# A change to a kernel

A Trainium2 kernel in raw Bass. Each change is traced through the code before it is run; then its result is given, and at the end why.

## The kernel

This version passes the check below. Parts that the changes do not touch are left out, as marked.

~~~python
import concourse.bass as bass
from concourse import mybir
from contextlib import ExitStack
def xattn_moe_kernel(nc, x, ctx, mask, Ws, W, w, b, Wcw, bcw, Wcb, bcb, gate_w, gate_b, w1, b1, w2, b2, out):
    fp32 = mybir.dt.float32
    i32 = mybir.dt.int32
    u32 = mybir.dt.uint32
    f32r = mybir.dt.float32r
    ALU = mybir.AluOpType
    ACT = mybir.ActivationFunctionType
    X = mybir.AxisListType.X
    ds = bass.ds
    P = 128
    B, S, D = x.shape
    T = ctx.shape[1]
    E, _, FF = w1.shape
    DC = D // P
    NI = S // P
    NF = FF // P
    TOK = B * S
    CAP = -(-5 * TOK // (4 * E))
    NS = CAP // P
    assert NS * P == CAP and NF % 8 == 0 and B % 2 == 0
    G = 4
    NG = -(-T // G)
    TP = NG * G
    HB_ = B // 2
    EPS = 1e-5
    NEG = 1e30
    BIG = 1.0e6
    MAGIC = 1597463007.0
    PAY = D + 4
    QF = 2
# ... lines 34 to 39 left out
    with st:
        def sb(name, shape, dt=fp32):
            return st.enter_context(nc.sbuf_tensor(name, shape, dt))
        def sem(name):
            return st.enter_context(nc.semaphore(name))
        def phase():
            return st.enter_context(ExitStack())
        def part(stack, name, shape, dt=fp32):
# ... lines 48 to 55 stand in the diff
        ones = sb("ones", [P, P])
        onesel = sb("onesel", [P, G, G])
        wsel = sb("wsel", [P, G, G])
        w_col = sb("w_col", [P, DC])
        b_col = sb("b_col", [P, DC])
# ... lines 61 to 67 stand in the diff
        active = sb("active", [T, B])
        kpos = sb("kpos", [T, 4, B])
# ... lines 70 to 73 left out
        counts = sb("counts", [1, 4, B])
        ctl = sb("ctl", [1, 2, B], i32)
# ... lines 76 to 86 stand in the diff
        ws_in = sb("ws_in", [P, 2, NI])
# ... lines 88 to 93 stand in the diff
        top = sb("top", [P, 2, NI])
        psum_e = sb("psum_e", [P, NI])
        run = sb("run", [P, NI + 1, E])
        cume = sb("cume", [P, 2, NI, E])
        pos = sb("pos", [P, 4, NI])
        out_idx = sb("out_idx", [P, NS], u32)
        load_n = sb("load_n", [1, 3, E])
# ... lines 101 to 117 stand in the diff
        perm = part(prelude, "perm", [T, B, T])
        wc_wide = part(prelude, "wc_wide", [P, 2, DC, P])
# ... lines 120 to 137 stand in the diff
        b2wide = part(experts, "b2wide", [P, 2, D])
        relu_out = part(experts, "relu_out", [P, QF, CAP])
# ... lines 140 to 143 left out
        w2h = [part(experts, f"w2h{k}", [P, QF, D], f32r) for k in (0, 1)]
        w2l = [part(experts, f"w2l{k}", [P, QF, D], f32r) for k in (0, 1)]
# ... lines 146 to 152 stand in the diff
        bankY = PS[:, 0:NS, :]
# ... lines 154 to 169 stand in the diff
        s_xn = sem("xn_ready")
        s_afull = sem("bankA_filled")
        s_afree = sem("bankA_read")
# ... lines 173 to 179 left out
        s_zs = sem("scores_shifted")
        s_exp = sem("exp_done")
# ... lines 182 to 189 stand in the diff
        s_cnt = sem("expert_counts_ready")
        s_slot = sem("slots_ready")
        s_store = [sem(f"x2_stored_{k}") for k in (0, 1)]
# ... lines 193 to 213 left out
        s_dn = sem("unit_added_to_output")
        s_u = sem("residual_rows_ready")
# ... lines 216 to 230 stand in the diff
            engine.wait_ge(semaphore, value)
# ... lines 232 to 262 stand in the diff
                sp.dma_start(b2wide[:, ds(e % 2, 1), :].rearrange("p k d -> p (k d)"),
                             b2[ds(e, 1), :].broadcast_to([P, D])).then_inc(s_b2, 16)
# ... lines 265 to 270 stand in the diff
                    sp.wait_ge(s_w1l, j + 1)
                    load_w1(e_to, i_to, k)
                    if rows:
                        sp.wait_ge(s_yr, e * NS + 1)
                        load_rows(e + 1)
                    sp.wait_ge(s_w2l, j + 1)
# ... lines 277 to 288 left out
            for k in (0, 1):
                sp.wait_ge(s_store[k], HB_ * 16 + 16)
            sp.wait_ge(s_yo, E * NS * 16)
            sp.wait_ge(s_blank, 16)
        @block.gpsimd
        def _(pool):
            pool.memset(ones[:, :], 1.0).then_inc(s_const, 1)
            pool.memset(ident[:, :], 0.0).then_inc(s_const, 1)
            pool.memset(blank[:, :], 0.0).then_inc(s_const, 1)
            pool.memset(onesel[:, :, :], 0.0).then_inc(s_const, 1)
            pool.memset(txtT[:, :, :, T:TP], 0.0).then_inc(s_const, 1)
# ... lines 300 to 315 left out
            pool.affine_select(out=ident[:, :], in_=ident[:, :], compare_op=ALU.not_equal, fill=1.0,
                               base=0, pattern=[[-1, P]], channel_multiplier=1).then_inc(s_const, 1)
            pool.affine_select(out=triu[:, :], in_=ones[:, :], compare_op=ALU.is_ge, fill=0.0,
                               base=0, pattern=[[1, P]], channel_multiplier=-1).then_inc(s_const, 1)
            pool.affine_select(out=onesel[:, :, :], in_=onesel[:, :, :], compare_op=ALU.not_equal, fill=1.0,
                               base=0, pattern=[[1, G], [-1, G]], channel_multiplier=0).then_inc(s_const, 1)
            pool.memset(blank[:, PAY - 1:PAY], BIG).then_inc(s_const, 1)
            pool.wait_ge(s_const, 17)
            pool.dma_start(buf.rearrange("(s p) d -> p s d", p=P),
                           blank[:, None, :].broadcast_to([P, E * NS, PAY])).then_inc(s_blank, 16)
            pool.sem_inc(s_payfree, 2)
            for k in (0, 1):
                pool.sem_inc(s_store[k], 16)
            pool.sem_inc(s_yfree, 1)
            pool.wait_ge(s_blank, 16)
            def batch(bb, k):
                wait_apart(pool, s_slot, bb + 1)
                for i in range(NI):
                    pool.indirect_dma_start(buf, bass.IndirectOffsetOnAxis(ap=slot_idx[k][:, i:i + 1], axis=0),
                                            pay[k][:, i, :], None, bounds_check=E * CAP - 1,
                                            oob_is_err=False).then_inc(s_scat, 16)
                pool.wait_ge(s_scat, (bb + 1) * NI * 16)
                pool.sem_inc(s_payfree, 1)
# ... lines 339 to 341 left out
            for k in (0, 1):
                pool.wait_ge(s_store[k], HB_ * 16 + 16)
# ... lines 344 to 352 left out
        def _(act):
            act.dma_start(gw_rows[:, :], gate_w).then_inc(s_ldw, 16)
            act.dma_start(b1rows[:, :], b1.rearrange("e (f p) -> (e f) p", p=P)).then_inc(s_ldw, 16)
            act.dma_start(w_col[:, :], w.rearrange("(c p) o -> p (c o)", p=P),
                          allow_slow_non_contiguous=True).then_inc(s_ldw, 16)
            act.dma_start(b_col[:, :], b.rearrange("o (c p) -> p (o c)", p=P),
                          allow_slow_non_contiguous=True).then_inc(s_ldw, 16)
            act.dma_start(wc_col[:, 0, :], Wcw.rearrange("o (c p) -> p (o c)", p=P),
                          allow_slow_non_contiguous=True).then_inc(s_ldw, 16)
            act.dma_start(wc_col[:, 1, :], Wcb.rearrange("o (c p) -> p (o c)", p=P),
                          allow_slow_non_contiguous=True).then_inc(s_ldw, 16)
            act.dma_start(bc_col[:, 0:1], bcw.rearrange("(a o) -> a o", a=1).broadcast_to([P, 1])).then_inc(s_ldw, 16)
            act.dma_start(bc_col[:, 1:2], bcb.rearrange("(a o) -> a o", a=1).broadcast_to([P, 1])).then_inc(s_ldw, 16)
            act.dma_start(gb_row[:, :], gate_b.rearrange("(a o) -> a o", a=1).broadcast_to([P, E])).then_inc(s_ldw, 16)
            f = 0
            def filled():
# ... lines 369 to 442 stand in the diff
                act.wait_ge(s_up, HP * j + HP)
                act.activation(w1h[k][:, :, :], w1s[k][:, :, :], ACT.Copy).then_inc(s_w1h, 1)
            def w2_high(j, k, n):
                act.wait_ge(s_w2[k], (n + 1) * 16)
                act.wait_ge(s_dn, j + 1)
                act.activation(w2h[k][:, :, :], w2s[k][:, :, :], ACT.Copy).then_inc(s_w2h, 1)
            def hidden(j):
                for m in range(HP):
                    act.wait_ge(s_hl, HP * j + m + 1)
                    wait_apart(act, s_up, HP * (j + 2) + m + 1)
                    for f in ([m] if m < QF else range(QF)):
                        src, cols = (bankH[f], slice(0, WIDE)) if m < QF else                             (bankH4[:, f * P:(f + 1) * P], slice(WIDE, CAP))
                        ins = act.activation(relu_out[:, f, cols], src, ACT.Relu, bias=b1T[:, ds(j * QF + f, 1)])
                    ins.then_inc(s_hf, 1)
            def x_high(fill, e, s, bank):
                act.wait_ge(s_xf, fill + 1)
                act.activation(xh[:, ds(e % 2, 1), :, ds(s * P, P)].rearrange("p k c n -> p (k c) n"),
                               bankH[bank].rearrange("p (c n) -> p c n", c=DC), ACT.Copy).then_inc(s_xh, 1)
# ... lines 461 to 505 left out
        def _(dve):
            def wait(engine, semaphore, value):
                engine.wait_ge(semaphore, value)
            class Chain:
                def __init__(self, semaphore, base):
                    self.semaphore, self.base, self.n = semaphore, base, 0
                def link(self, ins, apart=False):
                    self.n += 1
                    ins.then_inc(self.semaphore, 1)
                    (wait_apart if apart else wait)(dve, self.semaphore, self.base + self.n)
# ... lines 516 to 518 left out
            dve.sem_inc(s_up, 2 * HP)
            dve.sem_inc(s_hf, HP)
# ... lines 521 to 527 stand in the diff
            dve.wait_ge(s_preA2, 1)
            cnt_cum, cnt_all = bankT[0:T, 0:B], bankT[:, B:2 * B]
# ... lines 530 to 550 left out
            dve.nop().then_inc(s_ctl, 1)
            pre.link(dve.memset(bankT, 0.0))
            dve.wait_ge(s_ldw, 9 * 16)
            for m in (0, 1):
# ... lines 555 to 592 stand in the diff
                with dve.Fori(0, n) as g:
                    kk = k0 + g
                    for t in range(G):
                        dve.wait_ge(s_h, kk * G + t + 1)
                        dve.wait_ge(s_hfree, kk * G + t + 3)
                        chain = Chain(s_gch, kk * 2 * G + 2 * t)
# ... lines 599 to 602 left out
                        dve.scalar_tensor_tensor(part, h_ring[:, t, 3, :], w_col[:, 3:4], part,
                                                 ALU.mult, ALU.add).then_inc(s_sum, 1)
                    dve.wait_ge(s_hfree, kk * G + G + G)
                    dve.wait_ge(s_row, kk + 1)
# ... lines 607 to 614 stand in the diff
                    return r[:, ds(bb, 1), :].broadcast_to([P, NI, T])
                ep.link(dve.tensor_tensor(z[:, :, :], rT, key_row(bias_row), ALU.add))
# ... lines 617 to 622 stand in the diff
                ep.link(dve.tensor_tensor(pw[:, 1, :, :], prob[:, :, :], key_row(cb_row), ALU.mult))
                dve.reciprocal(rden[:, :], nd[:, 0, :])
# ... lines 625 to 657 stand in the diff
                ep.link(dve.tensor_tensor(eq[:, :, :], lg[:, :, :], top_wide, ALU.is_equal))
                ep.link(dve.tensor_tensor(eq[:, :, :], eq[:, :, :], erev[:, None, :].broadcast_to([P, NI, E]), ALU.mult))
# ... lines 660 to 671 stand in the diff
                ep.link(dve.tensor_tensor(cume[:, 0, :, :], cnt, run[:, 0:NI, :], ALU.add))
                ep.link(dve.tensor_tensor(cume[:, 0, :, :], cume[:, 0, :, :], onehot[:, :, :], ALU.mult))
                ep.link(dve.tensor_tensor(cume[:, 1, :, :], onehot[:, :, :],
                                          ebase[:, None, :].broadcast_to([P, NI, E]), ALU.mult))
                ep.link(dve.tensor_reduce(pos[:, 0:2, :], cume[:, :, :, :], X, ALU.add))
# ... lines 677 to 691 stand in the diff
                                       tile_edge[:, :, :], ALU.is_gt))
            fin.link(dve.tensor_reduce(load_n[:, 1, :], past_tile[:, :, :], X, ALU.add))
# ... lines 694 to 706 left out
            def hidden(j, k):
                for m in range(HP):
                    part_of = (slice(None), m, slice(0, WIDE)) if m < QF else (slice(None), slice(None), slice(WIDE, CAP))
                    src, high, low = relu_out[part_of], hh[k][part_of], hl[k][part_of]
                    dve.wait_ge(s_dn, j + 1)
                    dve.wait_ge(s_hf, HP * (j + 1) + m + 1)
                    dve.tensor_copy(high, src).then_inc(s_hh, 1)
                    dve.wait_ge(s_hh, HP * j + m + 1)
                    dve.tensor_tensor(low, src, high.bitcast(fp32), ALU.subtract).then_inc(s_hl, 1)
            def x_rows(fill, e, s, b):
# ... lines 717 to 721 left out
                dve.tensor_scalar(hx[b][:, :], tile(0, D), tile(D, D + 1), tile(D + 1, D + 2),
                                  ALU.subtract, ALU.mult).then_inc(s_hx, 1)
            def x_low(fill, e, s, bank):
                dve.wait_ge(s_xh, fill + 1)
                cols = [q[:, ds(e % 2, 1), :, ds(s * P, P)].rearrange("p k c n -> p (k c) n") for q in (xh, xl)]
                dve.tensor_tensor(cols[1], bankH[bank].rearrange("p (c n) -> p c n", c=DC), cols[0].bitcast(fp32),
                                  ALU.subtract).then_inc(s_xl, 1)
# ... lines 729 to 737 left out
            def finish(e):
# ... lines 739 to 741 left out
                for s in range(NS):
                    dve.scalar_tensor_tensor(y_out[:, s, :], bankY[:, s, :], rows[:, s, D + 2:D + 3], y_out[:, s, :],
                                             ALU.mult, ALU.add).then_inc(s_yr, 1)
# ... lines 745 to 783 left out
        def _(pe):
            pe.wait_ge(s_const, 17)
# ... lines 786 to 792 stand in the diff
                nonlocal f
# ... lines 794 to 800 stand in the diff
                    ins = pe.matmul(bk[:, c * T:(c + 1) * T], ctx_sb[:, n, c * P:(c + 1) * P], perm[:, n, :],
                                    start=True, stop=True)
                ins.then_inc(s_preA, 1)
            for hf in (0, 1):
                bk = bank()
# ... lines 806 to 808 left out
                ins.then_inc(s_preA, 1)
# ... lines 810 to 812 left out
            pe.wait_ge(s_preF, B)
            for m in (0, 1):
                for hf in (0, 1):
                    bk = bank()
                    for c in range(DC):
# ... lines 818 to 823 stand in the diff
                    for c in range(DC):
                        ins = pe.matmul(bk[:, 0:HB_ * T], Ws_sb[:, c, c2 * P:(c2 + 1) * P], keys(c, hf),
# ... lines 826 to 859 stand in the diff
                k0 = pe.value_load(ctl[0:1, 1, ds(bb, 1)], min_val=0, max_val=B * NG)
                with pe.Fori(0, n) as g:
                    kk = k0 + g
                    pe.wait_ge(s_rfree, kk + 1)
                    bk = bankR[:, ds(kk % 2, 1), :].rearrange("p a f -> p (a f)")
                    for t in range(G):
                        wait_apart(pe, s_h, kk * G + t + 1)
                        pe.matmul(bk, wsel[:, t, :], h_ring[:, t, 0, :], start=(t == 0), stop=False)
                        wait_apart(pe, s_sum, kk * G + t + 1)
                        pe.matmul(bk, onesel[:, t, :], partial[:, t % 2, :], start=False,
                                  stop=(t == G - 1)).then_inc(s_hfree, 1)
                    wait_apart(pe, s_rfree, kk + 3)
                    for i in range(NI):
# ... lines 873 to 904 stand in the diff
                    emit(NW - 1)
# ... lines 906 to 958 left out
            def expert(e, last):
                n = pe.value_load(tiles_ctl[0:1, ds(e, 1)], min_val=1, max_val=NS)
                base = (e + 1) * len(FILLS)
# ... lines 962 to 1003 left out
~~~

## The check

Each version is built for the chip and then run in the instruction-level simulator with its race detector on. The run must end, and the outputs must be finite and agree with the reference within bounds. A version can fail by a data race, a semaphore race, a deadlock, NaN or inf, wrong values, a read of memory that it has not written, or a refusal by the build. The simulator fills memory that was never written with NaN and refuses most reads of bytes that still belong to an earlier tile.

## Change 1, to the kernel above

~~~diff
--- before.py
+++ after.py
@@ -48,8 +48,6 @@
             return stack.enter_context(nc.sbuf_tensor(name, shape, dt))[(slice(None),) * len(shape)]
         b1T = sb("b1T", [P, E * NF])
         tiles_ctl = sb("tiles_ctl", [1, E], i32)
-        w1s = [sb(f"w1s{k}", [P, DC, QF * P]) for k in (0, 1)]
-        w2s = [sb(f"w2s{k}", [P, QF, D]) for k in (0, 1)]
         slot_idx = [sb(f"slot_idx{k}", [P, NI], u32) for k in (0, 1)]
         ident = sb("ident", [P, P])
         triu = sb("triu", [P, P])
@@ -61,7 +59,6 @@
         wc_col = sb("wc_col", [P, 2, DC])
         bc_col = sb("bc_col", [P, 2])
         gwT = sb("gwT", [P, DC, E])
-        gw_rows = sb("gw_rows", [E, D])
         gb_row = sb("gb_row", [P, E])
         mask_i = sb("mask_i", [T, B], i32)
         maskf = sb("maskf", [T, B])
@@ -76,11 +73,16 @@
         erev = sb("erev", [P, E])
         ebase = sb("ebase", [P, E])
         tokid = sb("tokid", [P, NI])
-        ln_st = sb("ln_st", [P, NI, 6])
-        ln_mv = sb("ln_mv", [P, NI, 2])
-        ln_v = sb("ln_v", [P, NI])
-        ln_y = sb("ln_y", [P, NI], i32)
-        ln_t = sb("ln_t", [P, 2, NI])
+        ln_st = sb("ln_st", [P, B, NI, 6])
+        ln_mv = sb("ln_mv", [P, B, NI, 2])
+        mean_x = sb("mean_x", [P, B, NI])
+        var_x = sb("var_x", [P, B, NI])
+        rstd_x = sb("rstd_x", [P, B, NI], i32)
+        std_x = sb("std_x", [P, B, NI])
+        rsq_v = sb("rsq_v", [P, B, NI])
+        rsq_t = sb("rsq_t", [P, 2, B, NI])
+        rstd_2 = sb("rstd_2", [P, 1, NI], i32)
+        affine = sb("affine", [P, 6, NI])
         mx = sb("mx", [P, NI])
         nd = sb("nd", [P, 3, NI])
         rden = sb("rden", [P, NI])
@@ -88,6 +90,8 @@
         ws = sb("ws", [P, 2, NI])
         lg = sb("lg", [P, NI, E])
         lgd = sb("lgd", [P, NI, E])
+        lraw = [sb(f"lraw{k}", [P, 3, NI, E]) for k in (0, 1)]
+        counts_in = sb("counts_in", [P, 3, NI, E])
         lge = sb("lge", [P, NI, E])
         eq = sb("eq", [P, NI, E])
         onehot = sb("onehot", [P, NI, E])
@@ -101,17 +105,6 @@
         tile_edge = sb("tile_edge", [1, E, NS - 1])
         past_tile = sb("past_tile", [1, E, NS - 1])
         attention = phase()
-        x_sb = [part(attention, f"x_sb{k}", [P, NI, D]) for k in (0, 1)]
-        xn = [part(attention, f"xn{k}", [P, NI, D]) for k in (0, 1)]
-        W_sb = part(attention, "W_sb", [P, DC, D])
-        xnT = part(attention, "xnT", [P, DC, S])
-        featT = part(attention, "featT", [P, DC, S])
-        txtT = part(attention, "txtT", [P, DC, B, TP])
-        bias_row = part(attention, "bias_row", [P, B, T])
-        cw_row = part(attention, "cw_row", [P, B, T])
-        cb_row = part(attention, "cb_row", [P, B, T])
-        pay = [part(attention, f"pay{k}", [P, NI, PAY]) for k in (0, 1)]
-        blank = part(attention, "blank", [P, PAY])
         prelude = phase()
         Ws_sb = part(prelude, "Ws_sb", [P, DC, D])
         ctx_sb = part(prelude, "ctx_sb", [T, B, D])
@@ -120,18 +113,30 @@
         ctxT = part(prelude, "ctxT", [P, DC, B, T])
         maskw = part(prelude, "maskw", [T, B, P])
         b1rows = part(prelude, "b1rows", [E * NF, P])
+        gw_rows = part(prelude, "gw_rows", [E, D])
         prelude.close()
         h_ring = part(attention, "h_ring", [P, G, DC, S])
         partial = part(attention, "partial", [P, 2, S])
         rho_rows = part(attention, "rho_rows", [G, S])
-        h2 = part(attention, "h2", [P, NI, D])
-        h2T = part(attention, "h2T", [P, DC, S])
         z = part(attention, "z", [P, NI, T])
         zs = part(attention, "zs", [P, NI, T])
         prob = part(attention, "prob", [P, NI, T])
         pw = part(attention, "pw", [P, 2, NI, T])
+        pay = [part(attention, f"pay{k}", [P, NI, PAY]) for k in (0, 1)]
+        W_sb = part(attention, "W_sb", [P, DC, D])
+        xn = part(attention, "xn", [P, NI, D])
+        xnT = part(attention, "xnT", [P, DC, S])
+        featT = [part(attention, f"featT{k}", [P, DC, S]) for k in (0, 1)]
+        txtT = part(attention, "txtT", [P, DC, B, TP])
+        bias_row = part(attention, "bias_row", [P, B, T])
+        cw_row = part(attention, "cw_row", [P, B, T])
+        cb_row = part(attention, "cb_row", [P, B, T])
+        blank = part(attention, "blank", [P, PAY])
+        x_all = part(attention, "x_all", [P, B, NI, D])
         attention.close()
         experts = phase()
+        w1s = [part(experts, f"w1s{k}", [P, DC, QF * P]) for k in (0, 1)]
+        w2s = [part(experts, f"w2s{k}", [P, QF, D]) for k in (0, 1)]
         xin = part(experts, "xin", [P, 2, NS, PAY])
         hx = [part(experts, f"hx{k}", [P, D]) for k in (0, 1)]
         y_out = part(experts, "y_out", [P, NS, D])
@@ -146,7 +151,8 @@
         hh = [part(experts, f"hh{k}", [P, QF, CAP], f32r) for k in (0, 1)]
         hl = [part(experts, f"hl{k}", [P, QF, CAP], f32r) for k in (0, 1)]
         PS = st.enter_context(nc.psum_tensor("PS", [P, 8, 512], fp32))
-        bankA = [PS[:, 0, :], PS[:, 1, :]]
+        bankA = [PS[:, q, :] for q in (0, 1, 6, 7)]
+        bankP = [PS[:, 2, :], PS[:, 3, :]]
         bankR = PS[0:G, 2:4, :]
         bankT = PS[:, 4, :]
         bankL = PS[:, 5, :]
@@ -154,16 +160,20 @@
         bankH = [PS[:, 5, :], PS[:, 6, :]]
         bankH4 = PS[:, 7, :]
         s_const = sem("const_built")
-        s_ld = sem("keys_and_mask_loaded")
+        s_mask = sem("mask_loaded")
+        s_ctx = sem("keys_loaded")
+        s_Ws = sem("key_projection_loaded")
         s_ldw = sem("small_weights_loaded")
         s_ldW = sem("W_loaded")
-        s_x = [sem(f"x_loaded_{k}") for k in (0, 1)]
+        s_x = [sem(f"x_loaded_{n}") for n in range(B)]
         s_blank = sem("slots_blanked")
         s_pre = sem("prelude_dve_step")
         s_preA = sem("prelude_bank_filled")
         s_preF = sem("prelude_bank_read")
         s_preA2 = sem("attended_keys_counted")
         s_perm = sem("permutations_built")
+        s_gw = sem("gate_weights_transposed")
+        s_gwr = sem("gate_weights_in_sbuf")
         s_wide = sem("wide_columns_built")
         s_ctl = sem("group_counts_ready")
         s_ln = sem("ln_chain")
@@ -182,8 +192,8 @@
         s_wsin = sem("gates_in_ready")
         s_ws = sem("gates_ready")
         s_x2 = sem("x2_ready")
-        s_h2 = sem("h2_ready")
-        s_log = sem("logits_ready")
+        s_lraw = sem("raw_logits_ready")
+        s_lread = sem("bankL_read")
         s_lgd = sem("logits_shifted")
         s_lge = sem("logits_exp_done")
         s_oh = sem("onehot_ready")
@@ -216,15 +226,16 @@
         s_yr = sem("expert_output_read")
         s_oidx = sem("token_numbers_ready")
         s_yo = sem("expert_rows_written")
+        rawL = bankL[:, 0:NI * E].rearrange("p (i e) -> p i e", i=NI)
+        cntL = bankL[:, NI * E:3 * NI * E].rearrange("p (q i e) -> p q i e", q=2, i=NI)
         def z_half(rows, hf):
             return rows[:, hf * HB_:(hf + 1) * HB_, :].rearrange("p b t -> p (b t)")
         WIDE = NW * P
         HP = QF + 1
         FILLS = [s for p in range(NU // 2 - 1) for s in (p, p + 2)]
         assert sorted(set(FILLS)) == list(range(NS))
-        PRE_FILLS = B + 2 + 4 + 2 * DC + 2
-        EPI_STEPS = 39
-        LN_STEPS = 13
+        PRE_FILLS = B + 2 + 4 + 2 * DC + 1
+        EPI_STEPS = 43
         def wait_apart(engine, semaphore, value):
             value = value if isinstance(value, int) else engine.to_reg(value)
             engine.wait_ge(s_const, 1)
@@ -232,31 +243,32 @@
         block = st.enter_context(nc.Block())
         @block.sync
         def _(sp):
-            sp.dma_start(mask_i[:, :], mask.rearrange("b t -> t b"), allow_slow_non_contiguous=True).then_inc(s_ld, 16)
-            sp.dma_start(ctx_sb, ctx.rearrange("b t d -> t b d")).then_inc(s_ld, 16)
-            for k in (0, 1):
-                sp.dma_start(x_sb[k], x[k].rearrange("(i p) d -> p i d", p=P)).then_inc(s_x[k], 16)
-            sp.dma_start(Ws_sb, Ws.rearrange("(c p) e -> p c e", p=P)).then_inc(s_ld, 16)
+            def load_x(n):
+                sp.dma_start(x_all[:, n, :, :], x[n].rearrange("(i p) d -> p i d", p=P)).then_inc(s_x[n], 16)
+            sp.dma_start(mask_i[:, :], mask.rearrange("b t -> t b"), allow_slow_non_contiguous=True)\
+              .then_inc(s_mask, 16)
+            load_x(0)
+            sp.dma_start(ctx_sb, ctx.rearrange("b t d -> t b d")).then_inc(s_ctx, 16)
             sp.dma_start(W_sb[:, :, :], W.rearrange("(c p) e -> p c e", p=P)).then_inc(s_ldW, 16)
+            sp.dma_start(Ws_sb, Ws.rearrange("(c p) e -> p c e", p=P)).then_inc(s_Ws, 16)
+            for n in range(1, B):
+                load_x(n)
             def load_w1(e, i, k):
                 sp.dma_start(w1s[k][:, :, :], w1[ds(e, 1), :, ds(i * QF * P, QF * P)]
                              .rearrange("e (c p) f -> p (e c) f", p=P)).then_inc(s_w1[k], 16)
             def load_w2(e, i, k):
                 sp.dma_start(w2s[k][:, :, :], w2[ds(e, 1), ds(i * QF * P, QF * P), :]
                              .rearrange("e (g p) d -> p (e g) d", p=P)).then_inc(s_w2[k], 16)
-            def batch(bb, k, last):
+            def batch(bb, k):
                 sp.wait_ge(s_x2, bb + 1)
-                if not last:
-                    sp.dma_start(x_sb[k], x[bb + 2].rearrange("(i p) d -> p i d", p=P)).then_inc(s_x[k], 16)
                 sp.dma_start(out[bb].rearrange("(i p) d -> p i d", p=P), pay[k][:, :, 0:D]).then_inc(s_store[k], 16)
+            with sp.Fori(0, HB_) as i:
+                for k in (0, 1):
+                    batch(2 * i + k, k)
+            sp.wait_ge(s_zs, B)
             for k in (0, 1):
                 load_w1(0, k, k)
                 load_w2(0, k, k)
-            with sp.Fori(0, HB_ - 1) as i:
-                for k in (0, 1):
-                    batch(2 * i + k, k, False)
-            for k in (0, 1):
-                batch(B - 2 + k, k, True)
             def load_rows(e):
                 sp.dma_start(xin[:, ds(e % 2, 1), :, :].rearrange("p k s d -> p (k s) d"),
                              buf[ds(e * CAP, CAP), :].rearrange("(s p) d -> p s d", p=P)).then_inc(s_xin, 16)
@@ -265,6 +277,8 @@
             sp.wait_ge(s_slot, B)
             sp.wait_ge(s_scat, B * NI * 16)
             sp.wait_ge(s_tiles, 1)
+            for k in (0, 1):
+                sp.wait_ge(s_store[k], HB_ * 16 + 16)
             load_rows(0)
             def expert(e, last):
                 def ahead(j, i, k, e_to, i_to, rows=False):
@@ -369,74 +383,51 @@
                 nonlocal f
                 f += 1
                 act.wait_ge(s_preA, f)
+                return bankP[(f - 1) % 2]
             for n in range(B):
-                filled()
-                act.activation(ctxT[:, :, n, :], bankA[(f - 1) % 2][:, 0:DC * T].rearrange("p (c t) -> p c t", c=DC),
+                bk = filled()
+                act.activation(ctxT[:, :, n, :], bk[:, 0:DC * T].rearrange("p (c t) -> p c t", c=DC),
                                ACT.Copy).then_inc(s_preF, 1)
             for hf in (0, 1):
-                filled()
-                act.activation(z_half(bias_row, hf), bankA[(f - 1) % 2][:, 0:HB_ * T], ACT.Copy).then_inc(s_preF, 1)
+                bk = filled()
+                act.activation(z_half(bias_row, hf), bk[:, 0:HB_ * T], ACT.Copy).then_inc(s_preF, 1)
             for which in (cw_row, cb_row):
                 for hf in (0, 1):
-                    filled()
-                    act.activation(z_half(which, hf), bankA[(f - 1) % 2][:, 0:HB_ * T], ACT.Copy).then_inc(s_preF, 1)
+                    bk = filled()
+                    act.activation(z_half(which, hf), bk[:, 0:HB_ * T], ACT.Copy).then_inc(s_preF, 1)
             act.wait_ge(s_ldw, 9 * 16)
             for c in range(DC):
                 for hf in (0, 1):
-                    filled()
+                    bk = filled()
                     act.activation(txtT[:, c, hf * HB_:(hf + 1) * HB_, 0:T],
-                                   bankA[(f - 1) % 2][:, 0:HB_ * T].rearrange("p (b t) -> p b t", b=HB_),
+                                   bk[:, 0:HB_ * T].rearrange("p (b t) -> p b t", b=HB_),
                                    ACT.Identity, bias=b_col[:, c:c + 1]).then_inc(s_preF, 1)
-            filled()
-            act.activation(gwT[:, :, :], bankA[(f - 1) % 2][:, 0:DC * E].rearrange("p (c e) -> p c e", c=DC),
-                           ACT.Copy).then_inc(s_preF, 1)
-            filled()
-            act.activation(b1T[:, :], bankA[(f - 1) % 2][:, 0:E * NF], ACT.Copy).then_inc(s_preF, 1)
+            bk = filled()
+            act.activation(b1T[:, :], bk[:, 0:E * NF], ACT.Copy).then_inc(s_preF, 1)
             assert f == PRE_FILLS
-            def feat_evacs(base):
-                for c in range(DC):
-                    act.wait_ge(s_afull, base + c + 1)
-                    act.activation(xnT[:, c, :], bankA[c % 2], ACT.Copy).then_inc(s_afree, 1)
-            def proj_evacs(base):
-                for c in range(DC):
-                    act.wait_ge(s_afull, base + DC + c + 1)
-                    act.activation(featT[:, c, :], bankA[c % 2], ACT.Copy).then_inc(s_afree, 1)
-            feat_evacs(0)
-            proj_evacs(0)
-            act.wait_ge(s_afree, 2 * DC)
             act.wait_ge(s_preF, PRE_FILLS)
             act.wait_ge(s_ctl, 1)
-            def batch(bb, last):
+            def batch(bb, k):
                 n = act.value_load(ctl[0:1, 0, ds(bb, 1)], min_val=1, max_val=NG)
                 k0 = act.value_load(ctl[0:1, 1, ds(bb, 1)], min_val=0, max_val=B * NG)
+                wait_apart(act, s_afree, 2 * DC * (bb + 1))
                 with act.Fori(0, n) as g:
                     for t in range(G):
                         wait_apart(act, s_hfree, (k0 + g) * G + t + 1)
                         for c in range(DC):
-                            ins = act.activation(h_ring[:, t, c, :], featT[:, c, :], ACT.Tanh,
+                            ins = act.activation(h_ring[:, t, c, :], featT[k][:, c, :], ACT.Tanh,
                                                  bias=txtT[:, c, ds(bb, 1), ds(g * G + t, 1)].rearrange("p b t -> p (b t)"))
                         ins.then_inc(s_h, 1)
-                base = 2 * DC + bb * 3 * DC
-                if not last:
-                    feat_evacs(base)
                 act.wait_ge(s_zs, bb + 1)
                 act.activation(prob[:, :, :], zs[:, :, :], ACT.Exp).then_inc(s_exp, 1)
                 act.wait_ge(s_wsin, bb + 1)
                 for m in (0, 1):
                     act.activation(ws[:, m, :], ws_in[:, m, :], ACT.Tanh, bias=bc_col[:, m:m + 1]).then_inc(s_ws, 1)
-                if not last:
-                    proj_evacs(base)
-                    base = base + 2 * DC
-                for c in range(DC):
-                    act.wait_ge(s_afull, base + c + 1)
-                    act.activation(h2T[:, c, :], bankA[c % 2], ACT.Copy).then_inc(s_afree, 1)
                 act.wait_ge(s_lgd, bb + 1)
                 act.activation(lge[:, :, :], lgd[:, :, :], ACT.Exp).then_inc(s_lge, 1)
-                if not last:
-                    act.wait_ge(s_afree, base + DC)
-            with act.Fori(0, B - 1) as bb:
-                batch(bb, False)
-            batch(B - 1, True)
+            with act.Fori(0, HB_) as i:
+                for k in (0, 1):
+                    batch(2 * i + k, k)
             act.wait_ge(s_tiles, 1)
             def w1_high(j, k, n):
                 act.wait_ge(s_w1[k], (n + 1) * 16)
@@ -521,7 +512,7 @@
             dve.sem_inc(s_hl, HP)
             dve.sem_inc(s_dn, 2)
             pre = Chain(s_pre, 0)
-            dve.wait_ge(s_ld, 3 * 16)
+            dve.wait_ge(s_mask, 16)
             dve.wait_ge(s_const, 17)
             pre.link(dve.tensor_copy(maskf[:, :], mask_i[:, :]))
             pre.link(dve.tensor_scalar(active[:, :], maskf[:, :], 0.0, None, ALU.is_gt))
@@ -555,38 +546,66 @@
                 for c in range(DC):
                     dve.tensor_scalar(wc_wide[:, m, c, :], ones[:, :], wc_col[:, m, c:c + 1], None, ALU.mult)
             dve.tensor_scalar(wsel[:, :, :], onesel[:, :, :], w_col[:, 0:1], None, ALU.mult).then_inc(s_wide, 1)
-            def rsqrt(chain, var):
-                y = ln_y[:, :].bitcast(fp32)
-                chain.link(dve.tensor_scalar(ln_v[:, :], var, EPS, None, ALU.add))
-                chain.link(dve.tensor_scalar(ln_y[:, :], ln_v[:, :].bitcast(i32), -0.5, MAGIC, ALU.mult, ALU.add))
+            def rsqrt(chain, y_bits, var, n):
+                v, t0, t1 = rsq_v[:, n, :], rsq_t[:, 0, n, :], rsq_t[:, 1, n, :]
+                y = y_bits.bitcast(fp32)
+                chain.link(dve.tensor_scalar(v, var, EPS, None, ALU.add))
+                chain.link(dve.tensor_scalar(y_bits, v.bitcast(i32), -0.5, MAGIC, ALU.mult, ALU.add))
                 for _ in range(3):
-                    chain.link(dve.tensor_tensor(ln_t[:, 0, :], y, y, ALU.mult))
-                    chain.link(dve.scalar_tensor_tensor(ln_t[:, 1, :], ln_t[:, 0, :], -0.5, ln_v[:, :],
-                                                        ALU.mult, ALU.mult))
-                    chain.link(dve.scalar_tensor_tensor(y, ln_t[:, 1, :], 1.5, y, ALU.add, ALU.mult))
-                return y
-            def moments(chain, src):
-                for i in range(NI - 1):
-                    dve.bn_stats(ln_st[:, i, :], src(i))
-                chain.link(dve.bn_stats(ln_st[:, NI - 1, :], src(NI - 1)), True)
-                for i in range(NI - 1):
-                    dve.bn_aggr(ln_mv[:, i, :], ln_st[:, i, :])
-                chain.link(dve.bn_aggr(ln_mv[:, NI - 1, :], ln_st[:, NI - 1, :]))
-            def ln1(ib, k):
-                chain = Chain(s_ln, (2 * ib + k) * LN_STEPS)
-                dve.wait_ge(s_x[k], (ib + 1) * 16)
-                moments(chain, lambda i: x_sb[k][:, i, :])
-                y = rsqrt(chain, ln_mv[:, :, 1])
+                    chain.link(dve.tensor_tensor(t0, y, y, ALU.mult))
+                    chain.link(dve.scalar_tensor_tensor(t1, t0, -0.5, v, ALU.mult, ALU.mult))
+                    chain.link(dve.scalar_tensor_tensor(y, t1, 1.5, y, ALU.add, ALU.mult))
+                return y, v
+            def moments(chain, batches):
+                for n in batches:
+                    dve.wait_ge(s_x[n], 16)
+                    for i in range(NI):
+                        ins = dve.bn_stats(ln_st[:, n, i, :], x_all[:, n, i, :])
+                chain.link(ins)
+                for n in batches:
+                    for i in range(NI):
+                        ins = dve.bn_aggr(ln_mv[:, n, i, :], ln_st[:, n, i, :])
+                chain.link(ins)
+                some = slice(batches[0], batches[-1] + 1)
+                dve.tensor_copy(mean_x[:, some, :], ln_mv[:, some, :, 0])
+                chain.link(dve.tensor_copy(var_x[:, some, :], ln_mv[:, some, :, 1]))
+                y, v = rsqrt(chain, rstd_x[:, some, :], var_x[:, some, :], some)
+                chain.link(dve.tensor_tensor(std_x[:, some, :], v, y, ALU.mult))
+            def one(tensor, n):
+                return tensor[:, ds(n, 1), :].rearrange("p b i -> p (b i)")
+            def normalise(n):
                 for i in range(NI):
-                    ins = dve.tensor_scalar(xn[k][:, i, :], x_sb[k][:, i, :], ln_mv[:, i, 0:1], y[:, i:i + 1],
+                    ins = dve.tensor_scalar(xn[:, i, :], x_all[:, ds(n, 1), i, :].rearrange("p b d -> p (b d)"),
+                                            one(mean_x, n)[:, i:i + 1], one(rstd_x.bitcast(fp32), n)[:, i:i + 1],
                                             ALU.subtract, ALU.mult)
                 ins.then_inc(s_xn, 1)
-                assert chain.n == LN_STEPS
-            ln1(0, 0)
-            ln1(0, 1)
+            def evac_x(n, c):
+                wait_apart(dve, s_afull, n * 2 * DC + c + 1)
+                dve.tensor_copy(xnT[:, c, :], bankA[c]).then_inc(s_afree, 1)
+            def evac_f(n, k, c):
+                wait_apart(dve, s_afull, n * 2 * DC + DC + c + 1)
+                dve.tensor_copy(featT[k][:, c, :], bankA[c]).then_inc(s_afree, 1)
+            dve.wait_ge(s_gw, 1)
+            dve.tensor_copy(gwT[:, :, :], bankP[1][:, 0:DC * E].rearrange("p (c e) -> p c e", c=DC)).then_inc(s_gwr, 1)
+            moments(pre, [0])
+            normalise(0)
+            for c in range(DC):
+                evac_x(0, c)
+            moments(pre, list(range(1, B)))
+            normalise(1)
+            for c in range(DC):
+                evac_f(0, 0, c)
+            dve.wait_ge(s_lraw, 1)
+            dve.tensor_copy(lraw[0][:, 0, :, :], rawL).then_inc(s_lread, 1)
             dve.wait_ge(s_preF, B + 2)
             pre.link(dve.tensor_scalar(bias_row[:, :, :], bias_row[:, :, :], -1.0, NEG, ALU.add, ALU.mult))
             dve.wait_ge(s_preF, B + 6)
+            for c in range(DC):
+                evac_x(1, c)
+            for c in range(DC):
+                evac_f(1, 1, c)
+            dve.wait_ge(s_lraw, 2)
+            dve.tensor_copy(lraw[1][:, 0, :, :], rawL).then_inc(s_lread, 1)
             def groups(bb):
                 n = dve.value_load(ctl[0:1, 0, ds(bb, 1)], min_val=1, max_val=NG)
                 k0 = dve.value_load(ctl[0:1, 1, ds(bb, 1)], min_val=0, max_val=B * NG)
@@ -607,8 +626,7 @@
                     dve.tensor_copy(rho_rows[:, :], bankR[:, ds(kk % 2, 1), :].rearrange("p a f -> p (a f)"))\
                        .then_inc(s_rfree, 1)
                 dve.wait_ge(s_row, k0 + n + 1)
-            def epilogue(ib, k, last):
-                bb = 2 * ib + k
+            def epilogue(bb, ib, k, last):
                 ep = Chain(s_ep, bb * EPI_STEPS)
                 rT = bankT.rearrange("p (i t) -> p i t", i=NI)[:, :, 0:T]
                 def key_row(r):
@@ -617,6 +635,9 @@
                 ep.link(dve.tensor_reduce(mx[:, :], z[:, :, :], X, ALU.max))
                 dve.tensor_tensor(zs[:, :, :], z[:, :, :], mx[:, :][:, :, None].broadcast_to([P, NI, T]),
                                   ALU.subtract).then_inc(s_zs, 1)
+                if not last:
+                    for c in range(DC):
+                        evac_x(bb + 2, c)
                 dve.wait_ge(s_exp, bb + 1)
                 dve.tensor_reduce(nd[:, 0, :], prob[:, :, :], X, ALU.add)
                 ep.link(dve.tensor_tensor(pw[:, 0, :, :], prob[:, :, :], key_row(cw_row), ALU.mult))
@@ -625,33 +646,37 @@
                 ep.link(dve.tensor_reduce(nd[:, 1:3, :], pw[:, :, :, :], X, ALU.add))
                 dve.tensor_tensor(ws_in[:, :, :], nd[:, 1:3, :], rden[:, None, :].broadcast_to([P, 2, NI]),
                                   ALU.mult).then_inc(s_wsin, 1)
+                if not last:
+                    evac_f(bb + 2, k, 0)
+                mean, var = one(mean_x, bb), one(var_x, bb)
+                rstd, std = one(rstd_x.bitcast(fp32), bb), one(std_x, bb)
+                gate, shift = ws[:, 0, :], ws[:, 1, :]
+                scale, offset, tmp, sq, to_h2 = (affine[:, q, :] for q in range(5))
+                dve.wait_ge(s_ws, 2 * bb + 2)
+                ep.link(dve.tensor_tensor(tmp, gate, rstd, ALU.mult))
+                dve.tensor_scalar(scale, tmp, 1.0, None, ALU.add)
+                ep.link(dve.tensor_tensor(sq, tmp, mean, ALU.mult))
+                ep.link(dve.tensor_tensor(offset, shift, sq, ALU.subtract))
                 dve.wait_ge(s_payfree, bb + 1)
                 dve.wait_ge(s_store[k], ib * 16 + 16)
-                dve.wait_ge(s_ws, 2 * bb + 2)
                 for i in range(NI):
-                    ins = dve.tensor_scalar(pay[k][:, i, 0:D], xn[k][:, i, :], ws[:, 0, i:i + 1], ws[:, 1, i:i + 1],
-                                            ALU.mult, ALU.add)
-                ep.link(ins)
-                for i in range(NI):
-                    ins = dve.tensor_tensor(pay[k][:, i, 0:D], pay[k][:, i, 0:D], x_sb[k][:, i, :], ALU.add)
-                ep.link(ins)
-                dve.nop().then_inc(s_x2, 1)
-                moments(ep, lambda i: pay[k][:, i, 0:D])
-                y = rsqrt(ep, ln_mv[:, :, 1])
-                for i in range(NI):
-                    ins = dve.tensor_scalar(h2[:, i, :], pay[k][:, i, 0:D], ln_mv[:, i, 0:1], y[:, i:i + 1],
-                                            ALU.subtract, ALU.mult)
-                ins.then_inc(s_h2, 1)
-                dve.tensor_copy(pay[k][:, :, D], ln_mv[:, :, 0])
+                    ins = dve.tensor_scalar(pay[k][:, i, 0:D], x_all[:, ds(bb, 1), i, :].rearrange("p b d -> p (b d)"),
+                                            scale[:, i:i + 1], offset[:, i:i + 1], ALU.mult, ALU.add)
+                ins.then_inc(s_x2, 1)
+                ep.link(dve.tensor_tensor(sq, scale, scale, ALU.mult))
+                dve.tensor_tensor(pay[k][:, :, D], mean, shift, ALU.add)
+                ep.link(dve.tensor_tensor(tmp, sq, var, ALU.mult))
+                y, _ = rsqrt(ep, rstd_2[:, :, :], tmp[:, None, :], slice(0, 1))
+                y = y.rearrange("p b i -> p (b i)")
                 dve.tensor_copy(pay[k][:, :, D + 1], y)
                 dve.tensor_copy(pay[k][:, :, D + 3], tokid[:, :])
-                ep.link(dve.tensor_scalar(pos[:, 3, :], tokid[:, :], float(S), None, ALU.add))
-                ep.link(dve.tensor_copy(tokid[:, :], pos[:, 3, :]))
-                if not last:
-                    ln1(ib + 1, k)
-                dve.wait_ge(s_log, bb + 1)
-                ep.link(dve.tensor_tensor(lg[:, :, :], bankL[:, 0:NI * E].rearrange("p (i e) -> p i e", i=NI),
-                                          gb_row[:, None, :].broadcast_to([P, NI, E]), ALU.add))
+                ep.link(dve.tensor_tensor(to_h2, scale, y, ALU.mult))
+                ep.link(dve.tensor_tensor(to_h2, to_h2, std, ALU.mult))
+                if not last:
+                    evac_f(bb + 2, k, 1)
+                raw = lraw[k][:, 0, :, :]
+                ep.link(dve.tensor_tensor(lg[:, :, :], raw, to_h2[:, :, None].broadcast_to([P, NI, E]), ALU.mult))
+                ep.link(dve.tensor_tensor(lg[:, :, :], lg[:, :, :], gb_row[:, None, :].broadcast_to([P, NI, E]), ALU.add))
                 ep.link(dve.tensor_reduce(top[:, 0, :], lg[:, :, :], X, ALU.max))
                 top_wide = top[:, 0, :][:, :, None].broadcast_to([P, NI, E])
                 dve.tensor_tensor(lgd[:, :, :], lg[:, :, :], top_wide, ALU.subtract).then_inc(s_lgd, 1)
@@ -660,12 +685,21 @@
                 ep.link(dve.tensor_reduce(top[:, 1, :], eq[:, :, :], X, ALU.max))
                 dve.tensor_tensor(onehot[:, :, :], eq[:, :, :], top[:, 1, :][:, :, None].broadcast_to([P, NI, E]),
                                   ALU.is_equal).then_inc(s_oh, 1)
+                ep.link(dve.tensor_scalar(pos[:, 3, :], tokid[:, :], float(S), None, ALU.add))
+                ep.link(dve.tensor_copy(tokid[:, :], pos[:, 3, :]))
+                if not last:
+                    evac_f(bb + 2, k, 2)
                 dve.wait_ge(s_lge, bb + 1)
                 ep.link(dve.tensor_reduce(psum_e[:, :], lge[:, :, :], X, ALU.add))
                 dve.reciprocal(pay[k][:, :, D + 2], psum_e[:, :])
                 dve.wait_ge(s_cnt, bb + 1)
-                cnt = bankL[:, 64:64 + NI * E].rearrange("p (i e) -> p i e", i=NI)
-                tot = bankL[:, 128:128 + NI * E].rearrange("p (i e) -> p i e", i=NI)
+                if not last:
+                    dve.wait_ge(s_lraw, bb + 3)
+                    dve.tensor_copy(lraw[k][:, 0, :, :], rawL)
+                chain_in = dve.tensor_copy(counts_in[:, 1:3, :, :], cntL)
+                chain_in.then_inc(s_lread, 1)
+                wait_apart(dve, s_lread, bb + 3)
+                cnt, tot = counts_in[:, 1, :, :], counts_in[:, 2, :, :]
                 ep.link(dve.tensor_copy(run[:, 0, :], run[:, NI, :]))
                 for i in range(NI):
                     ep.link(dve.tensor_tensor(run[:, i + 1, :], run[:, i, :], tot[:, i, :], ALU.add))
@@ -677,15 +711,19 @@
                 ep.link(dve.tensor_scalar(pos[:, 2, :], pos[:, 0, :], float(CAP), BIG, ALU.is_gt, ALU.mult))
                 ep.link(dve.scalar_tensor_tensor(pos[:, 3, :], pos[:, 0, :], -1.0, pos[:, 1, :], ALU.add, ALU.add))
                 dve.tensor_tensor(slot_idx[k][:, :], pos[:, 3, :], pos[:, 2, :], ALU.add).then_inc(s_slot, 1)
+                if not last:
+                    evac_f(bb + 2, k, 3)
                 assert ep.n == EPI_STEPS, ep.n
             dve.sem_inc(s_row, 1)
             with dve.Fori(0, HB_ - 1) as i:
                 for k in (0, 1):
+                    dve.wait_ge(s_afull, 2 * DC * (2 * i + k + 1) + DC)
+                    normalise(2 * i + k + 2)
                     groups(2 * i + k)
-                    epilogue(i, k, False)
+                    epilogue(2 * i + k, i, k, False)
             for k in (0, 1):
                 groups(B - 2 + k)
-                epilogue(HB_ - 1, k, True)
+                epilogue(B - 2 + k, HB_ - 1, k, True)
             fin = Chain(s_fin, 0)
             fin.link(dve.tensor_copy(load_n[:, 0, :], run[0:1, NI, :]))
             fin.link(dve.tensor_tensor(past_tile[:, :, :], load_n[:, 0, :][:, :, None].broadcast_to([1, E, NS - 1]),
@@ -786,7 +824,40 @@
             pe.wait_ge(s_pre, 2)
             pe.matmul(bankT[0:T, 0:B], triu[0:T, 0:T], active[:, :], start=True, stop=True)
             pe.matmul(bankT[:, B:2 * B], ones[0:T, :], active[:, :], start=True, stop=True).then_inc(s_preA2, 1)
-            pe.wait_ge(s_ld, 3 * 16)
+            gate_cols = bankP[1]
+            pe.wait_ge(s_ldw, 9 * 16)
+            for c in range(DC):
+                ins = pe.transpose(gate_cols[:, c * E:(c + 1) * E], gw_rows[:, c * P:(c + 1) * P], ident[0:E, 0:E])
+            ins.then_inc(s_gw, 1)
+            def transposed(n):
+                pe.wait_ge(s_xn, n + 1)
+                for c in range(DC):
+                    if not (isinstance(n, int) and n == 0):
+                        wait_apart(pe, s_afree, n * 2 * DC - DC + c + 1)
+                    for i in range(NI):
+                        ins = pe.transpose(bankA[c][:, i * P:(i + 1) * P], xn[:, i, c * P:(c + 1) * P], ident[:, :])
+                    ins.then_inc(s_afull, 1)
+            def raw_logits(n):
+                wait_apart(pe, s_afree, n * 2 * DC + DC)
+                if not (isinstance(n, int) and n == 0):
+                    pe.wait_ge(s_lread, n)
+                for i in range(NI):
+                    for c in range(DC):
+                        ins = pe.matmul(bankL[:, i * E:(i + 1) * E], xnT[:, c, i * P:(i + 1) * P], gwT[:, c, :],
+                                        start=(c == 0), stop=(c == DC - 1))
+                ins.then_inc(s_lraw, 1)
+            def project(chunks):
+                for c2 in chunks:
+                    for c in range(DC):
+                        ins = pe.matmul(bankA[c2], W_sb[:, c, c2 * P:(c2 + 1) * P], xnT[:, c, :],
+                                        start=(c == 0), stop=(c == DC - 1))
+                    ins.then_inc(s_afull, 1)
+            transposed(0)
+            pe.wait_ge(s_gwr, 1)
+            pe.wait_ge(s_ldW, 16)
+            raw_logits(0)
+            project(range(DC))
+            pe.wait_ge(s_ctx, 16)
             pe.wait_ge(s_perm, 1)
             f = 0
             def bank():
@@ -794,7 +865,7 @@
                 f += 1
                 if f > 2:
                     pe.wait_ge(s_preF, f - 2)
-                return bankA[(f - 1) % 2]
+                return bankP[(f - 1) % 2]
             for n in range(B):
                 bk = bank()
                 for c in range(DC):
@@ -818,6 +889,7 @@
                         ins = pe.matmul(bk[:, 0:HB_ * T], wc_wide[:, m, c, :], keys(c, hf),
                                         start=(c == 0), stop=(c == DC - 1))
                     ins.then_inc(s_preA, 1)
+            pe.wait_ge(s_Ws, 16)
             for c2 in range(DC):
                 for hf in (0, 1):
                     bk = bank()
@@ -826,34 +898,12 @@
                                         start=(c == 0), stop=(c == DC - 1))
                     ins.then_inc(s_preA, 1)
             bk = bank()
-            pe.wait_ge(s_ldw, 9 * 16)
-            for c in range(DC):
-                ins = pe.transpose(bk[:, c * E:(c + 1) * E], gw_rows[:, c * P:(c + 1) * P], ident[0:E, 0:E])
-            ins.then_inc(s_preA, 1)
-            bk = bank()
             pe.transpose(bk[:, 0:E * NF], b1rows[:, :], ident[:, :]).then_inc(s_preA, 1)
             assert f == PRE_FILLS
             pe.wait_ge(s_preF, PRE_FILLS)
-            def take(u, first=False):
-                if not first:
-                    pe.wait_ge(s_afree, u - 1)
-            def features(base, k, bb, first):
-                pe.wait_ge(s_xn, bb + 1)
-                for c in range(DC):
-                    take(base + c, first and c < 2)
-                    for i in range(NI):
-                        ins = pe.transpose(bankA[c % 2][:, i * P:(i + 1) * P], xn[k][:, i, c * P:(c + 1) * P], ident[:, :])
-                    ins.then_inc(s_afull, 1)
-                for c2 in range(DC):
-                    take(base + DC + c2)
-                    for c in range(DC):
-                        if c2 == 0:
-                            pe.wait_ge(s_afree, base + c + 1)
-                        ins = pe.matmul(bankA[c2 % 2], W_sb[:, c, c2 * P:(c2 + 1) * P], xnT[:, c, :],
-                                        start=(c == 0), stop=(c == DC - 1))
-                    ins.then_inc(s_afull, 1)
-            pe.wait_ge(s_ldW, 16)
-            features(0, 0, 0, True)
+            transposed(1)
+            raw_logits(1)
+            project(range(DC))
             pe.wait_ge(s_ctl, 1)
             def batch(bb, k, last):
                 n = pe.value_load(ctl[0:1, 0, ds(bb, 1)], min_val=1, max_val=NG)
@@ -873,32 +923,22 @@
                         ins = pe.matmul(bankT[:, ds(g * G + i * P, G)], rho_rows[:, i * P:(i + 1) * P],
                                         ident[0:G, 0:G], start=True, stop=True)
                     ins.then_inc(s_row, 1)
-                base = 2 * DC + bb * 3 * DC
-                if not last:
-                    features(base, 1 - k, bb + 1, False)
-                    base = base + 2 * DC
-                pe.wait_ge(s_h2, bb + 1)
-                for c in range(DC):
-                    take(base + c)
-                    for i in range(NI):
-                        ins = pe.transpose(bankA[c % 2][:, i * P:(i + 1) * P], h2[:, i, c * P:(c + 1) * P], ident[:, :])
-                    ins.then_inc(s_afull, 1)
-                pe.wait_ge(s_afree, base + DC)
-                for i in range(NI):
-                    for c in range(DC):
-                        ins = pe.matmul(bankL[:, i * E:(i + 1) * E], h2T[:, c, i * P:(i + 1) * P], gwT[:, c, :],
-                                        start=(c == 0), stop=(c == DC - 1))
-                ins.then_inc(s_log, 1)
+                if not last:
+                    transposed(bb + 2)
+                    raw_logits(bb + 2)
+                    project(range(DC - 1))
                 pe.wait_ge(s_oh, bb + 1)
+                pe.wait_ge(s_lread, bb + 2)
                 oh = onehot[:, :, :].rearrange("p i e -> p (i e)")
-                pe.matmul(bankL[:, 64:64 + NI * E], triu[:, :], oh, start=True, stop=True)
-                pe.matmul(bankL[:, 128:128 + NI * E], ones[:, :], oh, start=True, stop=True).then_inc(s_cnt, 1)
+                pe.matmul(bankL[:, NI * E:2 * NI * E], triu[:, :], oh, start=True, stop=True)
+                pe.matmul(bankL[:, 2 * NI * E:3 * NI * E], ones[:, :], oh, start=True, stop=True).then_inc(s_cnt, 1)
+                if not last:
+                    project([DC - 1])
             with pe.Fori(0, HB_ - 1) as i:
                 for k in (0, 1):
                     batch(2 * i + k, k, False)
-            batch(B - 2, 0, False)
-            batch(B - 1, 1, True)
-            pe.wait_ge(s_slot, B)
+            for k in (0, 1):
+                batch(B - 2 + k, k, True)
             pe.wait_ge(s_tiles, 1)
             def by_tiles(n, emit):
                 with pe.If(n < NW):
~~~

### Trace

**Step 1, hunks in order.**
- w1s/w2s move to the experts phase, gw_rows to prelude. ln_* scratch becomes per-batch mean_x, var_x, rstd_x, std_x; affine, lraw, counts_in are new.
- Attention tensors now follow `prelude.close()`; x_all holds all B batches; xn is single, featT double.
- bankA becomes banks 0,1,6,7; bankP is 2,3. s_ld splits into s_mask, s_ctx, s_Ws; s_x has B entries; s_gw, s_gwr, s_lraw, s_lread are new; s_h2, s_log go.
- PRE_FILLS drops by one; EPI_STEPS becomes 43.
- SP: loads x up front; weight loads wait on s_zs; store waits precede load_rows(0).
- ACT: no bankA evacuations, one wait on s_afree. DVE: does them, computes LN2 algebraically.
- PE: transposed/raw_logits/project; the h2 path and the s_slot wait go.

**Step 2, sizes.** The code suits DC=4, NI=4, four bankA entries. bankY/bankH point to NS=5, so with B=8, E=8, CAP=640. T is not printed; HB_*T in a bank gives T≤128.

**Step 3, does the prelude overlay something live?** Prelude bytes: Ws_sb 8192, ctx_sb 16384, perm 32T, wc_wide 4096, ctxT 128T, maskw 4096, b1rows 512, gw_rows 2048: 35328+160T. h_ring 32768, partial 4096, rho_rows 2048, z..pw 80T: 38912+80T, then pay 16512, so W_sb starts at 55424+80T. For T≤128 that is beyond the prelude, so W_sb, xn, xnT, txtT and x_all, written early, are clear. Overlaid are h_ring, partial, rho_rows, z.., pay. ACT writes h_ring after `act.wait_ge(s_preF, PRE_FILLS)`; DVE writes partial after s_h from ACT; pay comes later still. Ordered.

**Step 4, space.** At T=128: 38912+10240+16512+W_sb 8192+xn 8192+xnT 8192+featT 16384+txtT 16384+rows 12288+blank 2064+x_all 65536 = 202896. The persistent tensors are about 10 KB, giving near 213500 against about 212,800. That is close, so T matters. But `pool.memset(txtT[:, :, :, T:TP], 0.0)` needs TP>T, so T is not a multiple of 4 and T=128 is out. At T=77 the sum is 187776, leaving about 25 KB.

**Step 5, experts overlay.** w1s and w2s take 16384 bytes, inside h_ring (32768). `sp.wait_ge(s_zs, B)` follows DVE's last s_row wait, thus every h_ring reader. xin runs to 57664 and may touch pay; `load_rows(0)` is behind s_scat, s_tiles and both s_store waits. hx touches pay's end but is written after xin arrives. blank's DMA is finished: DVE waits s_payfree≥3, whose increment follows the pool's s_blank wait.

**Step 6, gate weights.** PE transposes gw_rows (after s_ldw 144) to bankP[1], s_gw=1. DVE copies, s_gwr=1; PE waits it before raw_logits(0) and before bank() touches bankP. PRE_FILLS matches: one fill removed on both sides.

**Step 7, bankA by numbers.** transposed(0): afull 1..4; evac_x(0): afree 1..4. raw_logits(0) waits 4. project: afull 5..8; evac_f(0): afree 5..8. transposed(1) waits afree 5,6,7,8 bank by bank; raw_logits(1) waits 12; project gives afull 13..16. Batch bb=0: normalise(2) waits afull 12, so xn is no longer read. transposed(2) waits afree 13..16. evac_x(2) overwrites xnT after evac_f(1,1,3) waited afull 16, so its readers have finished. Middle bb=3: normalise(5) waits afull 36, produced in PE batch 2. Last feature n=7 is made in batch 5. Batches 6 and 7 make none.

**Step 8, can PE and DVE block each other?** In batch bb PE issues transposed, raw_logits and project(0..2) before waiting s_oh. DVE reaches s_oh needing afull up to +DC+2 only (evac_f 0,1). evac_f 2 comes from the same three projections. evac_f 3 follows s_cnt, and PE's project([3]) follows the count matmuls. No cycle. ACT's s_afree 8(bb+1) is met by epilogue bb-2. featT[k] is overwritten after DVE has waited all s_h of batch bb.

**Step 9, bankL.** lread is 1 and 2 after the two initial copies; epilogue bb makes it bb+3. raw_logits(1) waits 1, raw_logits(2) waits 2, raw_logits(bb+2) waits bb+2, so the counts of bb-1 are already copied. Count matmuls occupy columns 32:96; `start=True` clears bits, not data, per the Trainium skill's page "PSUM — Partial Sum Buffer", so the finished raw logits in 0:32 survive. In each epilogue DVE reads only after s_cnt, the two initial copies read after s_lraw, and PE writes again only after s_lread: no bank collision. Last batch waits B+1=9, given by epilogue 6.

**Step 10, are initial lraw reads safe on DVE?** No wait names s_lread there. The Trainium skill's page on VectorE perf modes warns that a same-engine read can be stale without a semaphore. The later pre.link (lraw[0]) and ep.link waits stand between; the queue is strict FIFO, so those completions cover the copies. Inside the loop `wait_apart(dve, s_lread, bb+3)` covers counts_in.

**Step 11, algebra.** scale=1+g·r, offset=s−g·r·m, so the new mean is m+s and the variance scale²·var. h2 = scale·(x−m)·y = xn·std·scale·y with std=v·r=1/r. It matches to_h2. tmp and sq are rewritten only after links. gb_row is added after scaling.

**Step 12, EPI_STEPS.** z,mx,pw,pw,nd 5; tmp,sq,offset 8; sq,tmp 10; rsqrt 11 gives 21; to_h2 twice 23; lg twice 25; top, eq, eq, top 29; pos, tokid 31; psum_e 32; run 5 gives 37; cume 3, pos 41; pos twice 43. Agrees.

**Step 13, operands.** DVE reading PSUM has one PSUM input per copy. `rstd_x.bitcast(fp32)` is called on what sb returns, not a slice as in `ln_y[:, :].bitcast(fp32)`; whether that object accepts it is not shown. wait_apart makes more registers on DVE; the limit is not shown either.

**Step 14, removed waits.** PE's s_slot wait goes, yet s_tiles comes from the later fin chain on DVE, covering all bank reads. The old s_ldw wait for b1rows moved earlier. The s_x2 increment now sits on the final pay write, and the store reads only 0:D.

**Step 15, forecast.** No fault follows from the lines. The riskiest access is xnT/bankL reuse across batches, closed by evac_f's afull wait and `pe.wait_ge(s_lread, n)`. What remains is build risk from the handle bitcast and registers. The version is expected to pass.

Verdict before the run: it passes the check (chance of passing: 77 in 100).

### Result

The version passed the check.

## Why change 1 passed

A near version failed with a data race:

~~~text
RaceCondition: Single-core race (core 0)
WRITE(W_sb) without proper synchronization with prior op WRITE(gw_rows) that updates small_weights_loaded to 16, but this WRITE only waited on small_weights_loaded >= 0. Both are SDMA packets (numbered per (queue, engine) ring, over the whole run, in the order their producers registered them): prior is packets on HWDGE queue of Activation (qActDynamicHW) engines 0,1,2,3,4,5,6,7 (#0 on engine 0); current is packets on HWDGE queue of SP (qSPDynamicHW) engines 0,1,2,3,4,5,6,7,8,9,10,11,12,13,14,15 (#3 on engine 0): different DMA queues, and nothing but a waited semaphore orders packets across que [cut]
[cut]
~~~

From that version to this one:

~~~diff
--- before.py
+++ after.py
@@ -123,4 +123,5 @@
         prob = part(attention, "prob", [P, NI, T])
         pw = part(attention, "pw", [P, 2, NI, T])
+        pay = [part(attention, f"pay{k}", [P, NI, PAY]) for k in (0, 1)]
         W_sb = part(attention, "W_sb", [P, DC, D])
         xn = part(attention, "xn", [P, NI, D])
@@ -132,5 +133,4 @@
         cb_row = part(attention, "cb_row", [P, B, T])
         blank = part(attention, "blank", [P, PAY])
-        pay = [part(attention, f"pay{k}", [P, NI, PAY]) for k in (0, 1)]
         x_all = part(attention, "x_all", [P, B, NI, D])
         attention.close()
~~~

The attention tensors now reuse the bytes freed by `prelude.close()`, while SP loads W_sb early with no wait. With DC=4, NI=4 and B=8 (inferred, not printed), the prelude ends at 35328+160T, and gw_rows is its last 2048 bytes. `pay = [part(attention, f"pay{k}", [P, NI, PAY]) for k in (0, 1)]` stands before W_sb, so W_sb starts at 38912+80T+16512 = 55424+80T, past the prelude for every T up to 128.

The near version had that `pay` line after blank. W_sb then started at about 38912+80T, and from T=46 up it covers bytes of the prelude's end. The message names exactly that pair: SP's write of W_sb against ACT's write of gw_rows, with small_weights_loaded waited only to 0, on different DMA queues. The rule, in the message and in the Trainium skill's DMA page, is that only a waited semaphore orders such DMAs.

In this version pay lies over the prelude's end instead. It is first written in the epilogue, after ACT's `act.wait_ge(s_preF, PRE_FILLS)` and the tanh and s_zs steps that depend on it. Placing the late-written tensors first thus keeps the unguarded loads clear.

On a chip. No chip run of this version is shown, and a pass in the simulator leaves that open.

The trace in hindsight. Step 3 decided it, with the right byte counts and the tensors written early.

Step 4, "leaving about 25 KB", is false: 212992−187776 = 25216 comes before the roughly 10 KB of persistent tensors, so about 15 KB. Step 5, "xin runs to 57664", is false: 2·5·516·4 = 20640 bytes after 16384 ends at 37024, below pay. Its "hx touches pay's end" is also false: hx ends at 41120, below pay's start for T of 28 or more. Step 14's "final pay write" is loose: the increment sits on the last write of columns 0:D, and columns D to D+3 are written after it, which the store does not read.

The pass settles step 13's doubts over the handle `bitcast` and registers, and step 4's over space. Step 4's T=77 was a guess; step 2's sizes were inferred.

To carry over. When a change lets one phase's tensors reuse another's bytes, add up both layouts and check that every tensor loaded by a DMA without a wait lies past the earlier phase's end; moving one allocation line can shift it back over.
